# A change to a kernel

A Trainium2 kernel in raw Bass. Each change is traced through the code before it is run; then its result is given, and at the end why.

## The inputs

From the reference program:

~~~python
kernel_name = 'mk_gnn_resnorm_d2_gnn_r8_b892a2'
~~~

The reference program's inputs, by name, type and shape:

~~~text
x: float32 [12500, 32]
src: int32 [200000]
dst: int32 [200000]
edge_attr_3: float32 [200000, 3]
edge_attr_32: float32 [200000, 32]
edge_attr_4: float32 [200000, 4]
edge_weight: float32 [200000]
L0_gnn_W1: float32 [32, 64]
L0_gnn_b1: float32 [64]
L0_gnn_W2: float32 [64, 256]
L0_gnn_b2: float32 [256]
L0_gnn_si_w0: float32 [8, 8]
L0_gnn_si_w1: float32 [8, 8]
L1_gnn_w1: float32 [1, 64]
L1_gnn_b1: float32 [64]
L1_gnn_w2: float32 [64, 384]
L1_gnn_b2: float32 [384]
~~~

## The kernel

This version passes the check below. Parts that the changes do not touch are left out, as marked.

~~~python
from contextlib import ExitStack
from math import pi, sqrt
import numpy as np
import concourse.bass as bass
from concourse import mybir
F32, BF16, I32, U8 = mybir.dt.float32, mybir.dt.bfloat16, mybir.dt.int32, mybir.dt.uint8
ALU = mybir.AluOpType
ACT = mybir.ActivationFunctionType
AX_X = mybir.AxisListType.X
P = 128
N_NODES, N_EDGES = 12500, 200000
MUL, FEAT = 8, 32
HID = 64
TILES = 16
CHUNK = TILES * P
RING = 2
CHUNKS = -(-N_EDGES // (CHUNK * RING)) * RING
ROUNDS = CHUNKS // RING
EDGES = CHUNKS * CHUNK
SETS = 4
SET = CHUNK // SETS
GROUP_TILES = 4
GROUPS = TILES // GROUP_TILES
N_GROUPS = CHUNKS * GROUPS
GROUP = GROUP_TILES * P
BLOCKS = -(-N_NODES // P)
PASSES_ALL = BLOCKS
FAR = float(4 * BLOCKS * P)
SELF_CHUNKS = -(-BLOCKS // 4)
FETCH_PARTS = (48, 40, 40)
FETCH_LOAD = 16
FETCH_EVERY = len(FETCH_PARTS)
FETCH_CHUNKS = RING * FETCH_EVERY
FETCH_ROUNDS = FETCH_CHUNKS // RING
FETCHES = ROUNDS // FETCH_ROUNDS
LN_EPS = 1e-5
PIECES = (slice(0, 25), slice(25, 50), slice(50, 74), slice(74, BLOCKS))
MM = MUL * MUL
W_PATHS, PATHS = (4, 7), (6, 7)
HALF_TILES = (4, 2)
HALVES = tuple(TILES // h for h in HALF_TILES)
PLAN = TILES + 2 * GROUPS
PE_SUMS = (((0, 8),), ((0, 6), (6, 12)))
PE_TILES = (8, 12)
BANKS = (1, 2)
LAST_TILES = -(-(N_EDGES - (CHUNKS - 1) * CHUNK) // GROUP) * GROUP_TILES
LAST_HALVES = tuple(LAST_TILES // h for h in HALF_TILES)
MLP_LOADS = (1, 2)
GEO = (4, 9)
FRAME_TILES = RING * TILES
EARLY_TILES = 1184
FRAME_STEPS = 17
# ... lines 53 to 62 left out
class Steps:
    def __init__(self, eng, sem, base=0):
        self.eng, self.sem, self.base, self.n = eng, sem, base, 0
    def done(self, instruction):
        instruction.then_inc(self.sem, 1)
        self.n += 1
        return self.n
    def need(self, n):
        self.eng.wait_ge(self.sem, self.base + n)
BODY_STEPS, PROLOGUE_STEPS, TAIL_STEPS = (8, 9), (7, 8), (8, 10)
def build(nc, x, x_nodes, x_self, src, dst, dst_rows, sh, feat, rel, dist, identity, w1_0, b1_0, w2_0, si, w1_1, b1_1,
          w2_1, src_fetched, out):
    x1 = nc.dram_tensor("x1_rows", [BLOCKS * P, FEAT], F32).ap()
    frame_dram = nc.dram_tensor("frames", [P, CHUNKS * TILES * GEO[1]], F32).ap()
    fetch_dram = nc.dram_tensor("fetch_offsets", [FETCHES, RING * P], I32).ap()
    off_dram = nc.dram_tensor("window_offsets", [N_GROUPS], I32).ap()
    rem_dram = nc.dram_tensor("window_remainders", [N_GROUPS], F32).ap()
    with ExitStack() as ctx:
        def sb(name, shape, dt=F32):
            return ctx.enter_context(nc.sbuf_tensor(name, shape, dt))
        def psum(name, shape, dt=F32):
            return ctx.enter_context(nc.psum_tensor(name, shape, dt))
        def sem(name):
            return ctx.enter_context(nc.semaphore(name))
        def slots(make):
            return [make(z) for z in range(RING)]
        table = sb("table", [P, BLOCKS + 1, FEAT])
# ... lines 90 to 113 left out
        frame_tmp = sb("frame_tmp", [P, 5, FRAME_TILES])
        dst_i = sb("dst_i", [P, 4 * GROUP], I32)
        dst_t = sb("dst_t", [P, CHUNKS * TILES], I32)
        rem_sb = sb("rem_sb", [P, N_GROUPS])
        si_sb = sb("si_sb", [P, P])
# ... lines 119 to 121 left out
        span = sb("span", [P, 4])
        fetch_index = sb("fetch_index", [1, RING * P], I32)
        fetch_all = sb("fetch_all", [FETCHES, RING * P], I32)
        fetched = slots(lambda z: sb(f"fetched{z}", [P, FEAT]))
        span_max = sb("span_max", [P, 2])
        fits = sb("fits", [P, 1])
        passes_f = sb("passes_f", [P, 1])
        passes_i = sb("passes_i", [P, 1], I32)
        start_i = sb("start_i", [P, 4], I32)
        off_i = sb("off_i", [P, 4], I32)
        rem_i = sb("rem_i", [P, 4], I32)
        rem_f = sb("rem_f", [P, 4])
        src_sb = slots(lambda z: sb(f"src{z}", [P, TILES], I32))
        geo_sb = slots(lambda z: sb(f"geo{z}", [P, TILES * max(GEO)]))
        mlp_sb = slots(lambda z: sb(f"mlp{z}", [P, CHUNK // 2]))
        rows = slots(lambda z: sb(f"rows{z}", [P, TILES, FEAT]))
        hidden = sb("hidden", [P, RING, CHUNK // 2])
        plan_sb = slots(lambda z: sb(f"slot_plan{z}", [P, PLAN]))
        gap = sb("gap", [P, TILES, P], BF16)
        onehot = slots(lambda z: sb(f"onehot{z}", [P, TILES, P], BF16))
        last_part = slots(lambda z: sb(f"last_part{z}", [P, TILES, FEAT], BF16))
        turned_end, paths_end = TILES * 9 * MUL, TILES * PATHS[1] * MUL
        t_a, t_b = (arena[:, a * turned_end:(a + 1) * turned_end] for a in range(2))
        q_sb, sums = ([arena[:, 2 * turned_end + (a * RING + z) * paths_end:2 * turned_end + (a * RING + z + 1) * paths_end]
                       for z in range(RING)] for a in range(2))
        split = slots(lambda z: sb(f"split{z}", [P, GROUPS, 2 * FEAT]))
        msg = slots(lambda z: sb(f"msg{z}", [P, TILES, FEAT]))
        rest = slots(lambda z: sb(f"rest{z}", [P, TILES, FEAT]))
        prod = sb("prod", [P, TILES * PATHS[1] * MM])
        xs = prod[:, 0:SELF_CHUNKS * P].rearrange("p (s c) -> p s c", c=P)
# ... lines 152 to 180 left out
        out_stored = sem("out_stored")
        setup_steps = sem("setup_steps")
        gather_turns = sem("gather_turns")
        dve_turns = sem("dve_turns")
        windows_moved = sem("windows_moved")
        indices_loaded = sem("indices_loaded")
        row_fetched = sem("row_fetched")
        fetch_turns = sem("fetch_turns")
        offsets_scaled = sem("offsets_scaled")
        offsets_stored = sem("offsets_stored")
        class LayerSemaphores:
            def __init__(self, n):
                self.per_chunk = []
                def ring(name, count=1):
                    made = slots(lambda z: sem(f"l{n}_{name}{z}"))
                    self.per_chunk += [(semaphore, count) for semaphore in made]
                    return made
                self.src_loaded = ring("src_loaded", 16)
                self.geo_loaded = ring("geo_loaded", 16)
                self.mlp_loaded = ring("mlp_loaded", 16 * MLP_LOADS[n])
                self.rows_gathered = slots(lambda z: sem(f"l{n}_rows_gathered{z}"))
                self.counts_reset = sem(f"l{n}_counts_reset")
                self.tile_moved = ring("tile_moved", 16)
                self.rows_read = ring("rows_read")
                self.rows_copied = ring("rows_copied")
                self.q_completed = ring("q_completed")
                self.geo_used = ring("geo_used")
                self.geo_copied = ring("geo_copied")
                self.hidden_summed = ring("hidden_summed", 2)
                self.hidden_ready = ring("hidden_ready", 2)
                self.weights_ready = ring("weights_ready", HALVES[n])
                self.weights_used = ring("weights_used", HALVES[n])
                self.products_summed = ring("products_summed", BANKS[n])
                self.sums_copied = ring("sums_copied", BANKS[n])
                self.messages_ready = ring("messages_ready")
                self.rest_ready = ring("rest_ready")
                self.parts_ready = ring("parts_ready")
                self.onehot_ready = ring("onehot_ready")
                self.scattered = ring("scattered")
# ... lines 220 to 224 left out
        layers = [LayerSemaphores(0), LayerSemaphores(1)]
        def upper_row(ap):
            return ap.bitcast(BF16)[:, 1::2]
        def upper(ap):
            return ap.bitcast(BF16)[:, :, 1::2]
        def products(n):
            return prod[:, 0:PE_TILES[n] * PATHS[n] * MM].rearrange("p (i h t c) -> p i h t c", i=MUL, h=2 - n, t=PE_TILES[n])
        def products_oi(n):
            return prod[:, PE_TILES[n] * PATHS[n] * MM:TILES * PATHS[n] * MM].rearrange(
                "p (h t c i) -> p h t c i", i=MUL, h=2 - n, t=TILES - PE_TILES[n])
        def summed_by_dve(n, q):
            return q * HALF_TILES[n] >= PE_TILES[n]
        def sums_by_half(n, z):
            return sums[z][:, 0:TILES * PATHS[n] * MUL].rearrange("p (h t c) -> p h t c", h=2 - n, t=TILES)
        block = ctx.enter_context(nc.Block())
        squares = [prod[:, SELF_CHUNKS * P:SELF_CHUNKS * P + EARLY_TILES * 3].rearrange("p (t c) -> p t c", c=3),
                   hidden[:].rearrange("p z c -> p (z c)")[:, 0:(CHUNKS * TILES - EARLY_TILES) * 3].rearrange(
                       "p (t c) -> p t c", c=3)]
        square_tiles = [slice(0, EARLY_TILES), slice(EARLY_TILES, CHUNKS * TILES)]
        def passes(eng):
            eng.wait_ge(windows_known, 1)
            return eng.value_load(passes_i[0:1, 0:1], min_val=1, max_val=PASSES_ALL)
        def round_of(eng, j, i):
            return eng.snap(j * ROUNDS + (i + 1))
        def next_chunk(z, r):
            return 1 - z, r + z
        @block.sync
        def _(sp):
            sp.dma_start(fetch_all[:], src_fetched).then_inc(loaded["fetch"], 16)
# ... lines 254 to 264 left out
            sp.dma_start(dst_t[:], dst).then_inc(loaded["dst"], 16)
            for s in layers:
                for semaphore, count in s.per_chunk:
                    sp.sem_inc(semaphore, count)
            sp.sem_inc(frames_stored, 16)
            sp.dma_start(rel_sb[:], rel).then_inc(loaded["rel"], 16)
            def load_source(n, z, r, k):
                s = layers[n]
                sp.wait_ge(s.rows_read[z], r)
                sp.dma_start(src_sb[z][:], src[bass.ds(k, 1)].rearrange("k p t -> p (k t)")
                             ).then_inc(s.src_loaded[z], 16)
            def load_mlp(n, z, r, k):
                s = layers[n]
                if n == 0:
                    sp.wait_ge(s.hidden_summed[z], r * 2)
                    sp.dma_start(mlp_sb[z][:, 0:SET], feat[bass.ds(k, 1)].rearrange("k p c -> p (k c)")
                                 ).then_inc(s.mlp_loaded[z], 16)
                else:
                    sp.wait_ge(s.hidden_ready[z], r * 2)
                    for a in range(2):
                        sp.dma_start(mlp_sb[z][a * HID:(a + 1) * HID, :],
                                     dist[bass.ds(k, 1), a, :].broadcast_to([HID, CHUNK // 2])
                                     ).then_inc(s.mlp_loaded[z], 16)
            def fetch_rows(n, a, part):
                rows_as_bytes = (x if n == 0 else x1).bitcast(U8).rearrange("r c -> (r c)")
                row = FEAT * 4
                end = sum(FETCH_PARTS[:part + 1])
                for p in range(end - FETCH_PARTS[part], end, FETCH_LOAD):
                    _, offsets = nc.values_load_multi_w_load_instructions(
                        fetch_index[0:1, a * P + p:a * P + min(p + FETCH_LOAD, end)], engines=(mybir.EngineType.SP,),
                        min_val=0, max_val=(N_NODES - 1) * row,
                        skip_runtime_bounds_check_because="the indices of the edges' sources are rows of the table")
                    for i, offset in enumerate(offsets):
                        sp.dma_start(fetched[a][p + i:p + i + 1, :].bitcast(U8),
                                     rows_as_bytes[bass.ds(offset, row)].unsqueeze(0)).then_inc(row_fetched, 16)
            def move_tile(n, a, r):
                s = layers[n]
                sp.wait_ge(row_fetched, 16 * P)
                sp.sem_clear(row_fetched)
                sp.wait_ge(s.rows_read[a], r)
                sp.wait_ge(s.rows_copied[a], r)
                sp.dma_start(rows[a][:, TILES - 1, :], fetched[a][:]).then_inc(s.tile_moved[a], 16)
            def stream(n, count):
                s = layers[n]
                with sp.Fori(0, count) as j:
                    with sp.Fori(0, FETCHES) as h:
                        f = sp.snap(j * FETCHES + h + 1 + n * (count * FETCHES))
                        r0 = round_of(sp, j, h * FETCH_ROUNDS)
                        sp.dma_start(fetch_index[:], fetch_dram[bass.ds(h, 1), :]).then_inc(indices_loaded, 16)
                        for m in range(FETCH_CHUNKS):
                            z, a = m % RING, m // FETCH_EVERY
                            r = round_of(sp, j, h * FETCH_ROUNDS + m // RING)
                            k = h * FETCH_CHUNKS + m
                            load_source(n, z, r, k)
                            load_mlp(n, z, r, k)
                            if m == 0:
                                for b in range(RING):
                                    sp.wait_ge(s.tile_moved[b], r0 * 16)
                                    sp.sem_inc(s.tile_moved[b], (b + 1) * 16)
                                sp.wait_ge(indices_loaded, f * 16)
                                if n == 1:
                                    sp.wait_ge(x1_stored, len(PIECES) * 16)
                                sp.sem_inc(fetch_turns, 1)
                            if m == FETCH_EVERY + 1:
                                sp.wait_ge(s.tile_moved[0], r * 16)
                                sp.sem_inc(s.tile_moved[0], 16)
                            fetch_rows(n, a, m % FETCH_EVERY)
                            if m % FETCH_EVERY == FETCH_EVERY - 1:
                                move_tile(n, a, r)
                    for z in range(RING):
                        r = round_of(sp, j, ROUNDS - 1)
                        sp.wait_ge(s.tile_moved[z], r * 16)
                        sp.sem_inc(s.tile_moved[z], 16)
                        load_source(n, z, r, (ROUNDS - 1) * RING + z)
                        load_mlp(n, z, r, (ROUNDS - 1) * RING + z)
            sp.wait_ge(offsets_stored, 16)
            count = passes(sp)
            stream(0, count)
            for a, piece in enumerate(PIECES):
                sp.wait_ge(nodes_ready, a + 1)
# ... lines 345 to 356 left out
        def _(pool):
            nc.gpsimd.iota(iota[:], pattern=[[1, P]], base=0, channel_multiplier=0,
                           allow_small_or_imprecise_dtypes=True)
            nc.gpsimd.iota(iota_p[:], pattern=[[0, 1]], base=0, channel_multiplier=1,
                           allow_small_or_imprecise_dtypes=True).then_inc(iota_ready, 1)
            pool.wait_ge(spans_reduced, 1)
            nc.gpsimd.partition_all_reduce(span_max[:, 1:2], span_max[:, 0:1], P,
                                           bass.bass_isa.ReduceOp.max).then_inc(spans_known, 1)
            def gather(n, z, r, tiles=TILES):
                s = layers[n]
                pool.wait_ge(s.rows_read[z], r)
                pool.wait_ge(s.rows_copied[z], r)
                pool.wait_ge(s.src_loaded[z], r * 16 + 16)
                pool.sem_inc(gather_turns, 1)
                table_rows = x if n == 0 else x1
                for t in range(tiles):
                    nc.gpsimd.indirect_dma_start(
                        out=rows[z][:, t, :], out_offset=None, in_=table_rows,
                        in_offset=bass.IndirectOffsetOnAxis(ap=src_sb[z][:, t:t + 1], axis=0),
                    ).then_inc(s.rows_gathered[z], 16)
                if tiles < TILES:
                    pool.inc_swdge_sem([s.rows_gathered[z]], [(TILES - tiles) * 16], mode="add")
            def reset_counts(n, r):
                s = layers[n]
                for z in range(RING):
                    pool.wait_ge(s.rows_read[z], r + 1)
                    pool.wait_ge(s.rows_copied[z], r + 1)
                pool.sem_inc(gather_turns, 1)
                pool.inc_swdge_sem(s.rows_gathered, [ROUNDS * 16 * TILES] * RING, mode="sub")
                pool.sem_inc(s.counts_reset, 1)
            def gather_all(n, count):
                with pool.Fori(0, count) as j:
                    with pool.Fori(0, FETCHES) as h:
                        for m in range(FETCH_CHUNKS):
                            gather(n, m % RING, round_of(pool, j, h * FETCH_ROUNDS + m // RING),
                                   TILES - (1 if m % FETCH_EVERY == FETCH_EVERY - 1 else 0))
                    for z in range(RING):
                        gather(n, z, round_of(pool, j, ROUNDS - 1), LAST_TILES if z == RING - 1 else TILES)
                    reset_counts(n, round_of(pool, j, ROUNDS - 1))
            for s in layers:
                pool.sem_inc(s.counts_reset, 1)
            count = passes(pool)
            gather_all(0, count)
            pool.wait_ge(x1_stored, len(PIECES) * 16)
            gather_all(1, count)
        @block.scalar
        def _(act):
            def spread_windows():
                act.wait_ge(windows_known, 1)
                act.dma_start(rem_dram.rearrange("(r c) -> r c", c=4), rem_f[0:N_GROUPS // 4, :]
                             ).then_inc(windows_stored, 16)
                act.dma_start(off_dram.rearrange("(r c) -> r c", c=4), off_i[0:N_GROUPS // 4, :]
                             ).then_inc(windows_stored, 16)
                act.wait_ge(windows_stored, 32)
                act.dma_start(rem_sb[:], rem_dram.unsqueeze(0).broadcast_to([P, N_GROUPS])).then_inc(loaded["rem"], 16)
                act.dma_start(offs0[:, GROUPS:], off_dram.unsqueeze(0)).then_inc(loaded["offs"], 16)
            def square_lengths():
                act.wait_ge(loaded["rel"], 16)
                for square, ts in zip(squares, square_tiles):
                    nc.scalar.activation(square, rel_sb[:, ts, :], ACT.Square).then_inc(rel_squared, 1)
            def root_lengths():
                act.wait_ge(lengths_squared, 2)
                nc.scalar.activation(lengths[:], lengths[:], ACT.Sqrt).then_inc(lengths_ready, 1)
            def store_frames(i, r):
                act.wait_ge(frames_ready, r)
                act.dma_start(frame_dram[:, bass.ds(i * (FRAME_TILES * GEO[1]), FRAME_TILES * GEO[1])],
                              frame[:].rearrange("p t c -> p (t c)")).then_inc(frames_stored, 16)
# ... lines 424 to 437 left out
            def load_geo(n, k, z, r):
                s = layers[n]
                act.wait_ge(s.geo_copied[z], r)
                if n == 0:
                    act.dma_start(geo_sb[z][:, 0:TILES * GEO[0]], sh[bass.ds(k, 1)].rearrange("k p c -> p (k c)")
                                  ).then_inc(s.geo_loaded[z], 16)
                else:
                    act.dma_start(geo_sb[z][:], frame_dram[:, bass.ds(k * (TILES * GEO[1]), TILES * GEO[1])]
                                  ).then_inc(s.geo_loaded[z], 16)
            def copy_geo(n, z, r):
                s = layers[n]
                act.wait_ge(s.geo_loaded[z], r * 16 + 16)
                act.wait_ge(s.geo_used[z], r)
                nc.scalar.activation(geo_ps[n][z], geo_sb[z][:, 0:TILES * GEO[n]], ACT.Copy).then_inc(s.geo_copied[z], 1)
            def copy_rows(n, i, z, r):
                s = layers[n]
                act.wait_ge(s.weights_used[z], r * HALVES[n])
                act.wait_ge(s.rows_gathered[z], i * (16 * TILES) + 16 * TILES)
                act.wait_ge(s.tile_moved[z], r * 16 + 16)
                s_ = rows[z][:, :, 0:MUL]
                if n == 0:
# ... lines 459 to 464 left out
            def complete_q(z, r):
                s = layers[1]
                q = q_sb[z][:].rearrange("p (t a i) -> p t a i", t=TILES, i=MUL)
                act.wait_ge(s.rows_read[z], r + 1)
                nc.scalar.activation(q[:, :, 1, :], q[:, :, 3, :], ACT.Copy).then_inc(s.q_completed[z], 1)
            def copy_plan(n, k, z, r, steps):
                act.wait_ge(layers[n].windows_split[z], r)
                steps.done(nc.scalar.activation(plan_sb[z][:], plan[:, bass.ds(k, 1), :].rearrange("p k c -> p (k c)"),
                                                ACT.Copy))
            def distances(n, z, r, half, steps):
                s = layers[n]
                if half == 0:
                    steps.need(steps.n)
                    act.wait_ge(s.onehot_ready[1 - z], r + z)
                for t in range(half * TILES // 2, (half + 1) * TILES // 2):
                    ins = nc.scalar.activation(gap[:, t, :], iota[:], ACT.Abs, bias=plan_sb[z][:, t:t + 1])
                steps.done(ins)
            def one_hots(n, z, steps):
                s = layers[n]
                for half in range(2):
                    steps.need(steps.n - 1 + half)
                    t0, t1 = half * TILES // 2, (half + 1) * TILES // 2
                    ins = nc.scalar.activation(onehot[z][:, t0:t1, :], gap[:, t0:t1, :], ACT.Relu, scale=-1.0, bias=1.0)
                ins.then_inc(s.onehot_ready[z], 1)
            def copy_sums(n, z, r, bank):
                s = layers[n]
                a, b = PE_SUMS[n][bank]
                cols = (b - a) * PATHS[n] * MUL
                act.wait_ge(s.products_summed[z], r * BANKS[n] + bank + 1)
                nc.scalar.activation(sums_by_half(n, z)[:, :, a:b, :],
                                     red[:, bank * 512:bank * 512 + cols].rearrange("p (h t c) -> p h t c", h=2 - n, t=b - a),
                                     ACT.Copy).then_inc(s.sums_copied[z], 1)
            def split_windows(n, z, r):
                s = layers[n]
                act.wait_ge(s.scattered[z], r + 1)
                for g in range(GROUPS):
                    for w in range(2):
                        ins = nc.scalar.activation(split[z][:, g, w * FEAT:(w + 1) * FEAT],
                                                   acc[:, g * FEAT:(g + 1) * FEAT], ACT.Identity,
                                                   scale=plan_sb[z][:, TILES + g * 2 + w:TILES + g * 2 + w + 1])
                ins.then_inc(s.windows_split[z], 1)
            def loop(n, count):
# ... lines 507 to 547 left out
                with act.Fori(0, count) as j:
# ... lines 549 to 555 left out
                    for z in range(RING):
                        for half in range(2):
                            hide(n, z, r0, half)
                    act.wait_ge(windows_moved, (0 if n == 0 else count) + j + 1)
                    copy_plan(n, 0, 0, r0, steps)
                    copy_rows(n, 0, 0, r0)
# ... lines 562 to 581 left out
            def squared_nodes(piece):
                return work[:, 0:BLOCKS * FEAT].rearrange("p (b f) -> p b f", f=FEAT)[:, piece, :]
            def square_nodes(n, a):
                act.wait_ge(centered, n * len(PIECES) + a + 1)
                nc.scalar.activation(squared_nodes(PIECES[a]), table[:, PIECES[a], :], ACT.Square).then_inc(squared, 1)
            def root_variances(n, a):
                act.wait_ge(var_ready, n * len(PIECES) + a + 1)
                nc.scalar.activation(node_b[:, PIECES[a]], node_a[:, PIECES[a]], ACT.Sqrt, scale=1.0 / FEAT,
                                     bias=eps[:, 0:1]).then_inc(std_ready, 1)
            def deviations(n):
                square_nodes(n, 0)
                for a in range(1, len(PIECES)):
                    square_nodes(n, a)
                    root_variances(n, a - 1)
                root_variances(n, len(PIECES) - 1)
# ... lines 597 to 607 left out
            deviations(0)
            act.wait_ge(frames_stored, act.snap(count * (16 * ROUNDS) + 16))
            loop(1, count)
            deviations(1)
        @block.tensor
        def _(pe):
# ... lines 614 to 621 left out
            def sum_hidden(n, z, r, half):
                s = layers[n]
                if half == 0:
                    pe.wait_ge(s.mlp_loaded[z], r * 16 + 16)
                    pe.wait_ge(s.hidden_ready[1 - z], (r + z) * 2)
                else:
                    pe.wait_ge(s.hidden_ready[z], r * 2 + 1)
                nc.tensor.matmul(hps[:], w1_sb[:, half, :], mlp_sb[z][:, 0:SET], start=True, stop=True
                                 ).then_inc(s.hidden_summed[z], 1)
            def weigh(n, z, r, halves, first=False):
                s = layers[n]
                H, T = HALVES[n], HALF_TILES[n]
                for q in halves:
                    if q == 0 or q == H // 2:
                        pe.wait_ge(s.hidden_ready[z], r * 2 + (1 if q == 0 else 2))
                    if q >= 2:
                        pe.wait_ge(s.weights_used[z], r * H + (q - 1))
# ... lines 639 to 644 left out
                    C, B = W_PATHS[n] * MM, T // 2
# ... lines 646 to 657 left out
            def sum_products(n, z, r, bank):
                s = layers[n]
                a, b = PE_SUMS[n][bank]
                cols = (b - a) * PATHS[n] * MUL
                pr = products(n)
                pe.wait_ge(s.weights_used[z], r * HALVES[n] + -(-b // HALF_TILES[n]))
                pe.wait_ge(s.sums_copied[1 - z], (r + z) * BANKS[n] - (BANKS[n] - 1 - bank))
                for i in range(MUL):
                    ins = nc.tensor.matmul(red[:, bank * 512:bank * 512 + cols], ident[:], pr[:, i, :, a:b, :],
                                           start=(i == 0), stop=(i == MUL - 1))
                ins.then_inc(s.products_summed[z], 1)
# ... lines 669 to 735 left out
        def _(dve):
            st = Steps(dve, setup_steps)
            def chain(instruction):
                st.need(st.done(instruction))
            def measure():
                for square, ts in zip(squares, square_tiles):
                    dve.wait_ge(rel_squared, 1 if ts.start == 0 else 2)
                    nc.vector.tensor_reduce(lengths[:, ts], square, AX_X, ALU.add).then_inc(lengths_squared, 1)
            ROWS = N_GROUPS // 4
# ... lines 745 to 772 left out
            def split_bias(n):
                C = W_PATHS[n] * MM
# ... lines 775 to 824 left out
            negkey0 = plan0[:, :, 0:TILES]
            def by_chunk(ap):
                return ap.rearrange("p (k t) -> p k t", t=TILES)
            st.done(nc.vector.tensor_scalar(negkey0, by_chunk(target), 0.0, FAR, ALU.is_lt, ALU.mult))
# ... lines 829 to 845 left out
                def then(ins):
                    st.need(st.done(ins))
# ... lines 848 to 870 left out
            flat = table[:].rearrange("p b f -> p (b f)")
            def vec_im(ap):
                return ap.rearrange("p t (i m) -> p t i m", m=3)
            def vec_mi(ap):
                return ap.rearrange("p t (i m) -> p t m i", m=3)
            def q_a(z):
                return q_sb[z][:, 0:TILES * 3 * MUL].rearrange("p (t a i) -> p t a i", t=TILES, a=3)
            def q_b(z):
                return q_sb[z][:, TILES * 3 * MUL:TILES * 6 * MUL].rearrange("p (t m i) -> p t m i", t=TILES, m=3)
            def q_all(z):
                return q_sb[z][:].rearrange("p (t a i) -> p t a i", t=TILES, i=MUL)
            def harmonics(z):
                return geo_ps[0][z].rearrange("p (t c) -> p t c", c=GEO[0])
            def frames(z):
                return geo_ps[1][z].rearrange("p (t f m) -> p t f m", t=TILES, m=3)
            def sums_of(n, z, half=0):
                return sums_by_half(n, z)[:, half].rearrange("p t (a o) -> p t a o", o=MUL)
            def multiply(n, z, r, q):
                s = layers[n]
                T = HALF_TILES[n]
# ... lines 891 to 901 left out
                if n == 0:
# ... lines 903 to 906 left out
                    if q == 0:
                        dve.wait_ge(s.rows_read[z], r + 1)
                        dve.wait_ge(s.rows_copied[z], r + 1)
                    ins = nc.vector.tensor_tensor(
# ... lines 911 to 918 left out
                ins.then_inc(s.weights_used[z], 1)
            def sum_tiles(n, z, r, st, tiles=TILES):
                s = layers[n]
                dve.wait_ge(s.weights_used[z], r * HALVES[n] + tiles // HALF_TILES[n])
                st.done(nc.vector.tensor_reduce(sums_by_half(n, z)[:, :, PE_TILES[n]:tiles, :],
                                                products_oi(n)[:, :, 0:tiles - PE_TILES[n]], AX_X, ALU.add))
            def cut_message(n, z, r):
                s = layers[n]
                dve.wait_ge(s.messages_ready[z], r + 1)
                nc.vector.tensor_tensor(rest[z][:], msg[z][:], upper(msg[z][:]), ALU.subtract).then_inc(s.rest_ready[z], 1)
            def cut_rest(n, z, r):
                s = layers[n]
                dve.wait_ge(s.rest_ready[z], r + 1)
                nc.vector.tensor_tensor(last_part[z][:], rest[z][:], upper(rest[z][:]), ALU.subtract
                                        ).then_inc(s.parts_ready[z], 1)
            def project(n, i, z, r, st):
                s = layers[n]
                dve.wait_ge(s.geo_copied[z], r + 1)
                dve.wait_ge(s.rows_gathered[z], i * (16 * TILES) + 16 * TILES)
                dve.wait_ge(s.tile_moved[z], r * 16 + 16)
                v_ = rows[z][:, :, MUL:FEAT]
                if n == 0:
# ... lines 941 to 949 left out
            def project_sum(n, z):
                s = layers[n]
                if n == 0:
                    ins = nc.vector.tensor_reduce(
                        q_a(z)[:, :, 1, :], t_a[:, 0:TILES * 3 * MUL].rearrange("p (t i m) -> p t i m", t=TILES, m=3),
                        AX_X, ALU.add)
                else:
                    ins = nc.vector.tensor_reduce(
                        q_sb[z][:].rearrange("p (t c) -> p t c", t=TILES)[:, :, 3 * MUL:6 * MUL],
                        t_a[:].rearrange("p (t c m) -> p t c m", t=TILES, m=3), AX_X, ALU.add)
                ins.then_inc(s.rows_read[z], 1)
            def scale_rows(z, st):
                sh0 = harmonics(z)[:, :, 0:1]
                st.done(nc.vector.tensor_tensor(q_a(z)[:, :, 0, :], rows[z][:, :, 0:MUL],
                                                sh0.broadcast_to([P, TILES, MUL]), ALU.mult))
                return st.done(nc.vector.tensor_tensor(q_b(z), vec_mi(rows[z][:, :, MUL:FEAT]),
                                                       sh0.unsqueeze(3).broadcast_to([P, TILES, 3, MUL]), ALU.mult))
            def differ(z, r, st):
                dve.wait_ge(layers[1].rows_read[z], r + 1)
                q = q_all(z)
                return st.done(nc.vector.tensor_tensor(q[:, :, 6, :], q[:, :, 4, :], q[:, :, 5, :], ALU.subtract))
            def add_window(g, cols, z, st):
                if g:
                    st.need(add_window.last)
                window = flat[:, bass.ds(cols[g], 2 * FEAT)]
                add_window.last = st.done(nc.vector.tensor_tensor(window, window, split[z][:, g, :], ALU.add))
            def load_columns(k):
                _, cols = nc.values_load_multi_w_load_instructions(
                    offs[0:1, bass.ds(k * GROUPS, GROUPS)], engines=(mybir.EngineType.DVE,), min_val=0,
                    max_val=(BLOCKS - 1) * FEAT)
                return cols
# ... lines 981 to 1020 left out
            def prologue0(r, st):
                dve.wait_ge(layers[0].geo_copied[1], r + 1)
                projected = project(0, 0, 0, r, st)
                scaled = scale_rows(0, st)
                st.need(projected)
                project_sum(0, 0)
                st.need(scaled)
                for q in range(HALVES[0]):
                    multiply(0, 0, r, q)
                sum_tiles(0, 0, r, st)
            def body1(i, z, r, st, last, tail, cols):
# ... lines 1032 to 1051 left out
                nc.vector.tensor_tensor(
                    turned.rearrange("p t f (o m) -> p t f o m", m=3),
                    msg[z][:, :, MUL:FEAT].rearrange("p t (f o) -> p t f o", f=3).unsqueeze(4)
                    .broadcast_to([P, TILES, 3, MUL, 3]),
                    frames(z).unsqueeze(3).broadcast_to([P, TILES, 3, MUL, 3]), ALU.mult).then_inc(s.geo_used[z], 1)
                if not tail:
                    multiply(1, z1, r1, 3)
# ... lines 1059 to 1081 left out
            def prologue1(r, st):
                dve.wait_ge(layers[1].geo_copied[1], r + 1)
                for z in range(RING):
                    st.need(project(1, 0, z, r, st))
                    project_sum(1, z)
                    st.need(differ(z, r, st))
                for q in range(HALVES[1]):
                    multiply(1, 0, r, q)
                sum_tiles(1, 0, r, st)
            def body(n, i, z, r, st, last, tail, cols):
                (body0, body1)[n](i, z, r, st, last, tail, cols)
            def loop(n, count):
                s = layers[n]
                with dve.Fori(0, count) as j:
                    r0 = round_of(dve, j, 0)
                    st = Steps(dve, s.dve_prologue, j * PROLOGUE_STEPS[n])
                    dve.wait_ge(s.onehot_ready[1], r0)
                    st.done(nc.vector.tensor_scalar(offs[:], offs[:], FEAT, None, ALU.add))
                    st.need(st.done(nc.vector.tensor_scalar(plan[:, :, 0:TILES], plan[:, :, 0:TILES], float(P), None,
# ... lines 1101 to 1134 left out
            def first_windows():
                st.done(nc.vector.tensor_scalar(offs[:], offs0[:], -FEAT, None, ALU.add))
                st.done(nc.vector.tensor_copy(plan[:, :, TILES:PLAN], plan0[:, :, TILES:PLAN]))
                chain(nc.vector.tensor_scalar(plan[:, :, 0:TILES], plan0[:, :, 0:TILES], -float(P), None, ALU.add))
            def center_nodes(a):
                nodes, mean = table[:, PIECES[a], :], node_c[:, PIECES[a]]
                chain(nc.vector.tensor_reduce(node_a[:, PIECES[a]], nodes, AX_X, ALU.add))
                chain(nc.vector.tensor_scalar(mean, node_a[:, PIECES[a]], 1.0 / FEAT, None, ALU.mult))
                nc.vector.tensor_tensor(nodes, nodes, mean.unsqueeze(2).broadcast_to(list(nodes.shape)), ALU.subtract
                                        ).then_inc(centered, 1)
            def add_squares(n, a):
                dve.wait_ge(squared, n * len(PIECES) + a + 1)
                sq_ = work[:, 0:BLOCKS * FEAT].rearrange("p (b f) -> p b f", f=FEAT)[:, PIECES[a], :]
                nc.vector.tensor_reduce(node_a[:, PIECES[a]], sq_, AX_X, ALU.add).then_inc(var_ready, 1)
            def scale_nodes(n, a):
                nodes, inverse = table[:, PIECES[a], :], node_c[:, PIECES[a]]
                dve.wait_ge(std_ready, n * len(PIECES) + a + 1)
                chain(nc.vector.reciprocal(inverse, node_b[:, PIECES[a]]))
                nc.vector.tensor_tensor(nodes, nodes, inverse.unsqueeze(2).broadcast_to(list(nodes.shape)), ALU.mult
                                        ).then_inc(nodes_ready, 1)
            def normalize(n):
                last = len(PIECES) - 1
                center_nodes(0)
                for a in range(1, last + 1):
                    center_nodes(a)
                    add_squares(n, a - 1)
                    if a > 1:
                        scale_nodes(n, a - 2)
                add_squares(n, last)
                scale_nodes(n, last - 1)
                scale_nodes(n, last)
# ... lines 1166 to 1175 left out
_OUT = ((N_NODES, FEAT), "float32")
def kernel(x, src, dst, edge_attr_3, edge_attr_32, edge_attr_4, edge_weight, L0_gnn_W1, L0_gnn_b1, L0_gnn_W2,
           L0_gnn_b2, L0_gnn_si_w0, L0_gnn_si_w1, L1_gnn_w1, L1_gnn_b1, L1_gnn_w2, L1_gnn_b2):
    import concourse.bacc as bacc
    from concourse.bass_utils import run_bass_kernel_spmd
    def padded(a, n, value):
        a = np.asarray(a)
        return np.concatenate([a, np.full((n - a.shape[0], *a.shape[1:]), value, a.dtype)])
    def by_partition(a):
        return np.swapaxes(a.reshape(CHUNKS, TILES, P, *a.shape[1:]), 1, 2)
    def all_by_partition(a):
        return np.swapaxes(by_partition(a), 0, 1).reshape(P, CHUNKS * TILES, *a.shape[1:])
# ... lines 1188 to 1190 left out
    tiles = np.arange(TILES).reshape(SETS // 2, 2, 2, 2).swapaxes(1, 2).ravel()
# ... lines 1192 to 1196 left out
    S = np.zeros((4, FEAT, 4, FEAT), np.float32)
# ... lines 1198 to 1201 left out
    def with_bias(w, b, paths):
        cols = np.concatenate([c.ravel() for c in paths])
        out = np.empty((P, 2, len(cols)), np.float32)
        out[:HID, 0] = out[HID:, 0] = np.asarray(w)[:, cols]
        out[:, 1] = np.asarray(b)[cols]
        return out.reshape(P, 2, len(paths), MM)
    i, o = np.arange(MUL)[:, None], np.arange(MUL)[None, :]
    w000, w011, w101, w110 = (p * MM + i * MUL + o for p in range(4))
    uv = o * MUL + i
    R00, R01, R10 = uv, MM + uv, 2 * MM + uv
    R0, R1, R2 = (3 * MM + uv * 3 + l for l in range(3))
    arrays = {
        "x": x,
        "x_nodes": np.swapaxes(x_pad[:BLOCKS * P].reshape(BLOCKS, P, FEAT), 0, 1),
        "x_self": x_pad.reshape(SELF_CHUNKS, 4, P, FEAT).transpose(1, 3, 0, 2).reshape(P, SELF_CHUNKS, P),
        "src": by_partition(padded(src, EDGES, 0)),
        "src_fetched": padded(src, EDGES, 0).reshape(CHUNKS, TILES, P)[
            FETCH_EVERY - 1:FETCHES * FETCH_CHUNKS:FETCH_EVERY, TILES - 1].reshape(FETCHES, RING * P),
        "dst": all_by_partition(dst_p),
        "dst_rows": dst_p.reshape(N_GROUPS // 4, 4 * GROUP),
        "sh": by_partition(padded(edge_attr_4, EDGES, 0)).reshape(CHUNKS, P, TILES * GEO[0]),
        "feat": np.swapaxes(feat, 2, 3).reshape(CHUNKS, P, SET),
        "rel": all_by_partition(padded(edge_attr_3, EDGES, 1)),
        "dist": padded(edge_weight, EDGES, 0).reshape(CHUNKS, TILES // 2, 2, P).swapaxes(1, 2).reshape(
            CHUNKS, 2, CHUNK // 2),
        "identity": np.eye(P, dtype=np.float32),
        "w1_0": W1.reshape(P, 2, 2 * HID),
        "b1_0": np.concatenate([b1_0, b1_0]),
        "w2_0": with_bias(L0_gnn_W2, L0_gnn_b2, (w000, w110, w011, w101)),
        "si": S.reshape(P, P),
        "w1_1": np.tile(np.asarray(L1_gnn_w1).reshape(HID, 1), (2, 1)),
        "b1_1": np.tile(np.asarray(L1_gnn_b1).reshape(HID, 1), (2, 1)),
# ... lines 1234 to 1237 left out
    for name, a in arrays.items():
        ins[f"in_{name}"] = np.ascontiguousarray(a)
        args[name] = nc.dram_tensor(f"in_{name}", a.shape, mybir.dt.from_np(a.dtype), kind="ExternalInput").ap()
    out = nc.dram_tensor("out_0", _OUT[0], F32, kind="ExternalOutput").ap()
# ... lines 1242 to 1245 left out
~~~

## The check

Each version is built for the chip and then run in the instruction-level simulator with its race detector on. The run must end, and the outputs must be finite and agree with the reference within bounds. A version can fail by a data race, a semaphore race, a deadlock, NaN or inf, wrong values, a read of memory that it has not written, or a refusal by the build. The simulator fills memory that was never written with NaN and refuses most reads of bytes that still belong to an earlier tile.

## Change 1, to the kernel above

~~~diff
--- before.py
+++ after.py
@@ -27,12 +27,14 @@
 PASSES_ALL = BLOCKS
 FAR = float(4 * BLOCKS * P)
 SELF_CHUNKS = -(-BLOCKS // 4)
-FETCH_PARTS = (48, 40, 40)
-FETCH_LOAD = 16
+FETCH_PARTS = (43, 43, 42)
+FETCH_LOAD = 15
 FETCH_EVERY = len(FETCH_PARTS)
 FETCH_CHUNKS = RING * FETCH_EVERY
 FETCH_ROUNDS = FETCH_CHUNKS // RING
 FETCHES = ROUNDS // FETCH_ROUNDS
+FETCH_PAIRS = FETCHES // 2
+SRC_GROUPS = FETCHES + 1
 LN_EPS = 1e-5
 PIECES = (slice(0, 25), slice(25, 50), slice(50, 74), slice(74, BLOCKS))
 MM = MUL * MUL
@@ -131,7 +133,7 @@
         off_i = sb("off_i", [P, 4], I32)
         rem_i = sb("rem_i", [P, 4], I32)
         rem_f = sb("rem_f", [P, 4])
-        src_sb = slots(lambda z: sb(f"src{z}", [P, TILES], I32))
+        src_sb = slots(lambda b: sb(f"src{b}", [P, FETCH_CHUNKS * TILES], I32))
         geo_sb = slots(lambda z: sb(f"geo{z}", [P, TILES * max(GEO)]))
         mlp_sb = slots(lambda z: sb(f"mlp{z}", [P, CHUNK // 2]))
         rows = slots(lambda z: sb(f"rows{z}", [P, TILES, FEAT]))
@@ -184,7 +186,7 @@
         dve_turns = sem("dve_turns")
         windows_moved = sem("windows_moved")
         indices_loaded = sem("indices_loaded")
-        row_fetched = sem("row_fetched")
+        row_fetched = slots(lambda a: sem(f"row_fetched{a}"))
         fetch_turns = sem("fetch_turns")
         offsets_scaled = sem("offsets_scaled")
         offsets_stored = sem("offsets_stored")
@@ -195,7 +197,7 @@
                     made = slots(lambda z: sem(f"l{n}_{name}{z}"))
                     self.per_chunk += [(semaphore, count) for semaphore in made]
                     return made
-                self.src_loaded = ring("src_loaded", 16)
+                self.src_loaded = slots(lambda b: sem(f"l{n}_src_loaded{b}"))
                 self.geo_loaded = ring("geo_loaded", 16)
                 self.mlp_loaded = ring("mlp_loaded", 16 * MLP_LOADS[n])
                 self.rows_gathered = slots(lambda z: sem(f"l{n}_rows_gathered{z}"))
@@ -244,6 +246,8 @@
         def passes(eng):
             eng.wait_ge(windows_known, 1)
             return eng.value_load(passes_i[0:1, 0:1], min_val=1, max_val=PASSES_ALL)
+        def src_loads(eng, j, pair, b):
+            return eng.snap(j * (FETCH_PAIRS + 1 - b) + (pair + 1))
         def round_of(eng, j, i):
             return eng.snap(j * ROUNDS + (i + 1))
         def next_chunk(z, r):
@@ -268,11 +272,9 @@
                     sp.sem_inc(semaphore, count)
             sp.sem_inc(frames_stored, 16)
             sp.dma_start(rel_sb[:], rel).then_inc(loaded["rel"], 16)
-            def load_source(n, z, r, k):
-                s = layers[n]
-                sp.wait_ge(s.rows_read[z], r)
-                sp.dma_start(src_sb[z][:], src[bass.ds(k, 1)].rearrange("k p t -> p (k t)")
-                             ).then_inc(s.src_loaded[z], 16)
+            def load_source(n, b, group):
+                sp.dma_start(src_sb[b][:], src[bass.ds(group, 1)].rearrange("g p t -> p (g t)")
+                             ).then_inc(layers[n].src_loaded[b], 16)
             def load_mlp(n, z, r, k):
                 s = layers[n]
                 if n == 0:
@@ -296,18 +298,18 @@
                         skip_runtime_bounds_check_because="the indices of the edges' sources are rows of the table")
                     for i, offset in enumerate(offsets):
                         sp.dma_start(fetched[a][p + i:p + i + 1, :].bitcast(U8),
-                                     rows_as_bytes[bass.ds(offset, row)].unsqueeze(0)).then_inc(row_fetched, 16)
+                                     rows_as_bytes[bass.ds(offset, row)].unsqueeze(0)).then_inc(row_fetched[a], 16)
             def move_tile(n, a, r):
                 s = layers[n]
-                sp.wait_ge(row_fetched, 16 * P)
-                sp.sem_clear(row_fetched)
+                sp.wait_ge(row_fetched[a], 16 * P)
+                sp.sem_clear(row_fetched[a])
                 sp.wait_ge(s.rows_read[a], r)
                 sp.wait_ge(s.rows_copied[a], r)
                 sp.dma_start(rows[a][:, TILES - 1, :], fetched[a][:]).then_inc(s.tile_moved[a], 16)
             def stream(n, count):
                 s = layers[n]
                 with sp.Fori(0, count) as j:
-                    with sp.Fori(0, FETCHES) as h:
+                    def group(h, b):
                         f = sp.snap(j * FETCHES + h + 1 + n * (count * FETCHES))
                         r0 = round_of(sp, j, h * FETCH_ROUNDS)
                         sp.dma_start(fetch_index[:], fetch_dram[bass.ds(h, 1), :]).then_inc(indices_loaded, 16)
@@ -315,8 +317,10 @@
                             z, a = m % RING, m // FETCH_EVERY
                             r = round_of(sp, j, h * FETCH_ROUNDS + m // RING)
                             k = h * FETCH_CHUNKS + m
-                            load_source(n, z, r, k)
                             load_mlp(n, z, r, k)
+                            if m == FETCH_CHUNKS - 1:
+                                sp.wait_ge(s.rows_read[RING - 1], r0)
+                                load_source(n, 1 - b, h + 1)
                             if m == 0:
                                 for b in range(RING):
                                     sp.wait_ge(s.tile_moved[b], r0 * 16)
@@ -325,17 +329,23 @@
                                 if n == 1:
                                     sp.wait_ge(x1_stored, len(PIECES) * 16)
                                 sp.sem_inc(fetch_turns, 1)
+                            if m == FETCH_EVERY:
+                                move_tile(n, 0, round_of(sp, j, h * FETCH_ROUNDS + (FETCH_EVERY - 1) // RING))
                             if m == FETCH_EVERY + 1:
                                 sp.wait_ge(s.tile_moved[0], r * 16)
                                 sp.sem_inc(s.tile_moved[0], 16)
                             fetch_rows(n, a, m % FETCH_EVERY)
-                            if m % FETCH_EVERY == FETCH_EVERY - 1:
-                                move_tile(n, a, r)
+                        move_tile(n, 1, r)
+                    for z in range(RING):
+                        sp.wait_ge(s.rows_read[z], round_of(sp, j, 0))
+                    load_source(n, 0, 0)
+                    with sp.Fori(0, FETCH_PAIRS) as pair:
+                        group(pair * 2, 0)
+                        group(pair * 2 + 1, 1)
                     for z in range(RING):
                         r = round_of(sp, j, ROUNDS - 1)
                         sp.wait_ge(s.tile_moved[z], r * 16)
                         sp.sem_inc(s.tile_moved[z], 16)
-                        load_source(n, z, r, (ROUNDS - 1) * RING + z)
                         load_mlp(n, z, r, (ROUNDS - 1) * RING + z)
             sp.wait_ge(offsets_stored, 16)
             count = passes(sp)
@@ -362,17 +372,18 @@
             pool.wait_ge(spans_reduced, 1)
             nc.gpsimd.partition_all_reduce(span_max[:, 1:2], span_max[:, 0:1], P,
                                            bass.bass_isa.ReduceOp.max).then_inc(spans_known, 1)
-            def gather(n, z, r, tiles=TILES):
+            def gather(n, z, r, m, b, loads, tiles=TILES):
                 s = layers[n]
                 pool.wait_ge(s.rows_read[z], r)
                 pool.wait_ge(s.rows_copied[z], r)
-                pool.wait_ge(s.src_loaded[z], r * 16 + 16)
+                if m == 0:
+                    pool.wait_ge(s.src_loaded[b], loads * 16)
                 pool.sem_inc(gather_turns, 1)
                 table_rows = x if n == 0 else x1
                 for t in range(tiles):
                     nc.gpsimd.indirect_dma_start(
                         out=rows[z][:, t, :], out_offset=None, in_=table_rows,
-                        in_offset=bass.IndirectOffsetOnAxis(ap=src_sb[z][:, t:t + 1], axis=0),
+                        in_offset=bass.IndirectOffsetOnAxis(ap=src_sb[b][:, m * TILES + t:m * TILES + t + 1], axis=0),
                     ).then_inc(s.rows_gathered[z], 16)
                 if tiles < TILES:
                     pool.inc_swdge_sem([s.rows_gathered[z]], [(TILES - tiles) * 16], mode="add")
@@ -386,12 +397,15 @@
                 pool.sem_inc(s.counts_reset, 1)
             def gather_all(n, count):
                 with pool.Fori(0, count) as j:
-                    with pool.Fori(0, FETCHES) as h:
-                        for m in range(FETCH_CHUNKS):
-                            gather(n, m % RING, round_of(pool, j, h * FETCH_ROUNDS + m // RING),
-                                   TILES - (1 if m % FETCH_EVERY == FETCH_EVERY - 1 else 0))
+                    with pool.Fori(0, FETCH_PAIRS) as pair:
+                        for b in range(2):
+                            for m in range(FETCH_CHUNKS):
+                                i = pair * (2 * FETCH_ROUNDS) + (b * FETCH_ROUNDS + m // RING)
+                                gather(n, m % RING, round_of(pool, j, i), m, b, src_loads(pool, j, pair, b),
+                                       TILES - (1 if m % FETCH_EVERY == FETCH_EVERY - 1 else 0))
                     for z in range(RING):
-                        gather(n, z, round_of(pool, j, ROUNDS - 1), LAST_TILES if z == RING - 1 else TILES)
+                        gather(n, z, round_of(pool, j, ROUNDS - 1), z, 0, src_loads(pool, j, FETCH_PAIRS, 0),
+                               LAST_TILES if z == RING - 1 else TILES)
                     reset_counts(n, round_of(pool, j, ROUNDS - 1))
             for s in layers:
                 pool.sem_inc(s.counts_reset, 1)
@@ -1214,7 +1228,7 @@
         "x": x,
         "x_nodes": np.swapaxes(x_pad[:BLOCKS * P].reshape(BLOCKS, P, FEAT), 0, 1),
         "x_self": x_pad.reshape(SELF_CHUNKS, 4, P, FEAT).transpose(1, 3, 0, 2).reshape(P, SELF_CHUNKS, P),
-        "src": by_partition(padded(src, EDGES, 0)),
+        "src": padded(src, SRC_GROUPS * FETCH_CHUNKS * CHUNK, 0).reshape(SRC_GROUPS, FETCH_CHUNKS * TILES, P).swapaxes(1, 2),
         "src_fetched": padded(src, EDGES, 0).reshape(CHUNKS, TILES, P)[
             FETCH_EVERY - 1:FETCHES * FETCH_CHUNKS:FETCH_EVERY, TILES - 1].reshape(FETCHES, RING * P),
         "dst": all_by_partition(dst_p),
~~~

### Trace

1. Hunks in order.
- Constants: `FETCH_PARTS = (43, 43, 42)`, `FETCH_LOAD = 15`, and new `FETCH_PAIRS` and `SRC_GROUPS`.
- `src_sb`: two slots, now `[P, 96]` I32 instead of `[P, 16]`.
- `row_fetched`: one semaphore per fetched buffer.
- `src_loaded`: taken out of `per_chunk`, now indexed by source slot.
- `src_loads` helper: the expected load count for a slot.
- `load_source(n, b, group)`: loads a whole group and no longer contains a wait.
- `fetch_rows` and `move_tile`: use `row_fetched[a]`.
- `stream`: the loop body becomes `def group(h, b)`, called in pairs. `load_source` moves to `m == FETCH_CHUNKS - 1`, and the moves go to `m == FETCH_EVERY` and after the loop.
- `gather` and `gather_all`: take `m`, `b`, `loads`, and wait on `src_loaded[b]` only at `m == 0`.
- Host: `src` is laid out by group.

2. Constants. CHUNKS = ceil(200000/4096)*2 = 98, ROUNDS = 49, FETCH_CHUNKS = 6, FETCH_ROUNDS = 3, FETCHES = 16, FETCH_PAIRS = 8, SRC_GROUPS = 17. Seventeen groups hold 102 chunks, and the last two real chunks, 96 and 97, are group 16 with m = 0 and 1. The fetch parts sum to 128. A part of 43 loads 15, 15 and 13 offsets, and 42 loads 15, 15 and 12, with the slice bounded by `min(p + FETCH_LOAD, end)`. No row is skipped or doubled.

3. Host layout. `reshape(17, 96, P).swapaxes(1, 2)` gives `[17, P, 96]`, where column `m * TILES + t` is tile t of chunk m. The gather reads `src_sb[b][:, m * TILES + t:m * TILES + t + 1]`, the same column. The DMA takes `src[group]` as `p (g t)`, shape `[P, 96]`, which matches the tile.

4. Space and semaphores. Source slots grow from 2 x 64 to 2 x 384 bytes per partition, 640 bytes more, and one semaphore is added. Declarations are partly left out, so no total can be formed. The growth is small.

5. Intended counts. `src_loaded` now starts at 0, since it left `per_chunk`. Slot 0 should receive the initial `load_source(n, 0, 0)` plus one load from each odd group, 1 + 8 = 9 per pass. Slot 1 should receive 8. `src_loads` uses `FETCH_PAIRS + 1 - b`, which is 9 and 8. The formula agrees with the intent; whether the loads really go to those slots is the next matter.

6. Which slot does `load_source(n, 1 - b, h + 1)` name? Trace `group(0, 0)`. At entry the parameter `b` is 0. At m = 0 the retained lines run `for b in range(RING):` with `sp.wait_ge(s.tile_moved[b], r0 * 16)`. This loop now sits inside `def group(h, b)`, so it rebinds the parameter. After it, `b` is 1. No later line restores it. At m = 5, `1 - b` is 0, so group 1 is loaded into slot 0 rather than slot 1.
For `group(1, 1)`, `b` enters as 1 and ends the inner loop as 1, so slot 0 again. The loop over pairs is a device loop around these two emitted bodies, so every trip has the same targets. Slot 0 receives 1 + 16 loads per pass, and slot 1 receives none.

7. What orders the load of group 1 into `src_sb[0]` against Pool's reads of group 0 there? Pool's `pair = 0, b = 0` trip reads slot 0 for m = 0 to 5. At m = 5 SP waits `s.rows_read[RING - 1]` for r0 = 1. `rows_read` is preset to 1 by the `per_chunk` increments, so this passes at once. It was meant to protect the other slot, whose last reader is the previous group.
Other waits of SP before that point include the following. `move_tile(n, 0, ...)` at m = 3 has r = 2 and needs `rows_read[0] >= 2`, so chunk 0 has been projected. `load_mlp` at m = 5 with n = 0 needs `hidden_summed[1] >= 6`, so chunk 3's hidden sums are done. At m = 4, `tile_moved[0] >= 48` covers the fetched tile of chunk 2. None of these is a signal from Pool's gather of chunk 5.

8. Pool's side. The gather of chunk 5 waits `rows_read[1] >= 3` and `rows_copied[1] >= 3`, and no `src_loaded` wait, since m is not 0. It therefore starts only after chunk 3 has been consumed, and it reads columns 80 to 94 of slot 0. Nothing in that list waits on SP's second load, and nothing SP waited on follows that gather. The write of columns 0 to 95 and the offset reads of columns 80 to 94 are unordered. The Trainium skill states on its DMA page that a completion semaphore is the ordering an author has between dependent DMAs; here none joins the two. This is a data race on `src_sb[0]`, and if the write lands first, chunk 5 gathers with group 1's indices.

9. Could the second load also confuse Pool's first wait, `src_loaded[0] >= 16`? SP reaches m = 5 only after `rows_read[0] >= 2`, which needs chunk 0 gathered, which needs that wait passed. The first wait is ordered ahead of the second load, so there is no semaphore race in that place.

10. What follows if the run goes on? Pool's `b = 1, m = 0` trip waits `src_loaded[1] >= 1 * 16`. Slot 1 is never loaded, so the semaphore stays at 0 and Pool stops there. Chunk 6 is never gathered, and the other engines stall behind it. That is a certain hang, but it is met after the gather of chunk 5.

11. Remaining places, briefly. `row_fetched[a]`: buffer 0 is fetched at m = 0 to 2 and moved at m = 3, buffer 1 is fetched at m = 3 to 5 and moved after the loop, and each semaphore is cleared by SP after its own full wait of 2048. Before `fetched[0]` is refilled in the next group, `tile_moved[0]` is waited on at m = 4. Before `fetched[1]` is refilled, `tile_moved[1]` is waited on at the next m = 0. The round passed at m = 3 is `round_of` of the index `(FETCH_EVERY - 1) // RING` = 1, so r = 2 in group 0, the round of chunk 2, which is right. The final `move_tile(n, 1, r)` uses r of m = 5, round 3, also right. `copy_rows`, `project` and the bodies are partly left out, but the deciding lines are all printed.

12. Weighing. The rebinding of `b` misdirects the load on every schedule. Its first consequence is the unordered write to `src_sb[0]` during group 0 while Pool still has that slot's gathers to issue. The hang on `src_loaded[1]` comes second, at the start of group 1. With the race detector on, the run is expected to stop at the race on the source indices; should the detector miss it, the run would hang instead.

Verdict before the run: it fails with a data race (chance of passing: 2 in 100).

### Result

The version failed with a data race.

~~~text
RaceCondition: Single-core race (core 0)
WRITE(src0) without proper synchronization with prior op READ(src0) that updates l0_rows_gathered1 to 272, but this WRITE only waited on l0_rows_gathered1 >= 256. The current op is SDMA packets on HWDGE queue of SP (qSPDynamicHW) engines 0,1,2,3,4,5,6,7,8,9,10,11,12,13,14,15 (#237 on engine 0).
Prior Instruction I-4109 :  PL DMACopy out=[dt.float32@rows1_set:[[512, 128], [1, 32]]] in=[dt.float32@in_x_set:[[32, 12500], [1, 32]], dt.int32@src0_set+48:[[96, 128], [1, 1]], R[Pool_last_index_4107]] queue=qPoolDynamic mode=Copy oob_is_err=True cce_op=AluOpType.bypass single_packet=False ant_dge_precooked=False  update:S[l0_rows_gathered1]+=16
Current Instruction I-939 :  SP DMACopy out=[dt.int32@src0_set:[[96, 128], [1, 96]], R64[SP_bcreg0_lo:SP_bcreg0_hi]] in=[dt.int32@in_src_set:R[SP_tmp_937][[96, 128], [1, 96]], R64[SP_bcreg0_lo:SP_bcreg0_hi]] queue=qSPDynamicHW mode=Copy oob_is_err=True cce_op=AluOpType.bypass single_packet=False ant_dge_precooked=True  update:S[l0_src_loaded0]+=16
~~~

## Trying a fix

Steps 6 to 8 found this: `WRITE(src0)` is SP's misdirected load. `src0_set+48` is chunk 3's tile 0, updating `l0_rows_gathered1` to 272 = 256 + 16; SP is covered only to 256, chunk 1. The repair must preserve parameter `b`, because both slots' counts depend on it.

~~~diff
--- before.py
+++ after.py
@@ -323,7 +323,7 @@
                                 load_source(n, 1 - b, h + 1)
                             if m == 0:
-                                for b in range(RING):
-                                    sp.wait_ge(s.tile_moved[b], r0 * 16)
-                                    sp.sem_inc(s.tile_moved[b], (b + 1) * 16)
+                                for slot in range(RING):
+                                    sp.wait_ge(s.tile_moved[slot], r0 * 16)
+                                    sp.sem_inc(s.tile_moved[slot], (slot + 1) * 16)
                                 sp.wait_ge(indices_loaded, f * 16)
                                 if n == 1:
~~~

Loads now alternate slots, giving 9 and 8 per pass, as `src_loads` expects. At `m == 5`, `rows_read[1] >= r0` covers the previous group's last chunk, and the earlier `move_tile` wait covers its chunk 4, so the overwritten slot has no pending reader. Space and semaphore totals stay the same. The remaining risk is a later deadlock or race that this early stop hid, especially from the moved `move_tile` calls beside partly printed bodies. Chance of passing: 88 in 100.

The patched version passed the check.

The pass confirms that with `b` intact the group loads alternate slots, and that in this run neither a race nor the hang of step 10 was met; the patched version was not run on a chip. The rename cures the fault. It adds no wait and gives up nothing of the change: the grouped loads, the two `row_fetched` semaphores and the later moves all stay. The new fetch parts and the moved `move_tile` calls passed only together with the rest.

## Why change 1 failed

A load may overwrite a source slot only once every gather that reads its indices has completed. In the kernel before the change, `load_source` itself waited `s.rows_read[z]` for the slot it refilled, and its loop had no slot parameter to clobber. The rule comes from the code and the message; the Trainium skill's DMA page agrees that the ordering an author has is the completion semaphore. A chip would be harmed: the bytes are unordered there too, and by the code Pool would then wait for ever on `src_loaded[1]` (not run).

The trace in hindsight. Step 6 decided it, by following `b` through the inner loop to `1 - b` = 0, and it holds; it rested on no left-out line. Steps 7 and 8 argued the race through chunk 5, columns 80 to 94. The reported pair is an earlier one, chunk 3 at column 48, with the same cause: chunk 3's `hidden_summed`, which SP waited on, does not show that its gathers are done. The hang of step 10 was not run; the patched version does not have it, since slot 1 is loaded there. The pass also leaves no reported fault in the fetch order of step 11.

To carry over. When a loop body is turned into a function with a buffer-slot parameter, check every inner loop variable and assignment in the body for the same name, and evaluate the slot index after them.
